# A change to a kernel

A Trainium2 kernel in raw Bass. Each change is traced through the code before it is run; then its result is given, and at the end why.

## The inputs

The reference program's inputs, by name, type and shape:

~~~text
x: float32 [10000, 512]
src: int32 [2500]
dst: int32 [2500]
edge_attr_8: float32 [2500, 8]
edge_weight: float32 [2500]
node_vec: float32 [10000]
L0_gnn_ln_g: float32 [512]
L0_gnn_ln_b: float32 [512]
L0_gnn_Wq: float32 [512, 512]
L0_gnn_bq: float32 [512]
L0_gnn_Wk: float32 [512, 512]
L0_gnn_bk: float32 [512]
L0_gnn_Wv: float32 [512, 512]
L0_gnn_bv: float32 [512]
L0_gnn_W1: float32 [512, 512]
L0_gnn_b1: float32 [512]
L0_gnn_W2: float32 [512, 512]
L0_gnn_b2: float32 [512]
L0_ffn_Wr: float32 [512, 4]
L0_ffn_br: float32 [4]
L0_ffn_Wgate: float32 [4, 512, 4]
L0_ffn_bgate: float32 [4, 4]
L0_ffn_W1: float32 [16, 512, 32]
L0_ffn_W3: float32 [16, 512, 32]
L0_ffn_W2: float32 [16, 32, 512]
L1_gnn_W0_1: float32 [512, 512]
L1_gnn_W1_1: float32 [512, 512]
L1_gnn_b1: float32 [512]
L1_gnn_W0_2: float32 [512, 512]
L1_gnn_W1_2: float32 [512, 512]
L1_gnn_b2: float32 [512]
L1_ffn_router_w: float32 [512, 8]
L1_ffn_w1: float32 [8, 512, 32]
L1_ffn_b1: float32 [8, 32]
L1_ffn_w2: float32 [8, 32, 512]
L1_ffn_b2: float32 [8, 512]
L1_ffn_gamma: float32 [8, 512]
L1_ffn_beta: float32 [8, 512]
~~~

## The kernel

This version passes the check below. Parts that the changes do not touch are left out, as marked.

~~~python
from contextlib import ExitStack
import concourse.bass as bass
from concourse import mybir
F32 = mybir.dt.float32
F32R = mybir.dt.float32r
BF16 = mybir.dt.bfloat16
I32 = mybir.dt.int32
ALU = mybir.AluOpType
ACT = mybir.ActivationFunctionType
X_AXIS = mybir.AxisListType.X
P = 128
D = 512
HALF_P = P // 2
KC = D // P
N = 10000
NG = 20
T = 4
GR = T * P
# ... lines 19 to 27 left out
HEADS = 8
HD = D // HEADS
# ... lines 30 to 32 left out
EXPERTS0 = 16
PER = P // EXPERTS0
XS = 4
SETS = 5
EXPERTS1 = 8
HID1 = 32
LOGITS = 2 * EXPERTS1
# ... lines 40 to 49 left out
def cols(g):
    return slice(0, LAST_COLS if g == NG - 1 else GR)
def hold(eng):
    eng.nop(nofuse=True)
class Steps:
    def __init__(self, eng, sem, base=0):
        self.eng, self.sem, self.base, self.n = eng, sem, base, 0
# ... lines 57 to 60 left out
    def settle(self):
        self.eng.wait_ge(self.sem, self.base + self.n)
    def link(self, ins):
        self(ins)
        self.settle()
class Core:
# ... lines 67 to 70 left out
    def sb(self, name, shape, dt=F32):
        return self.stack.enter_context(self.nc.sbuf_tensor(f"{self.tag}_{name}", shape, dt, side=self.side))
    def ps(self, name):
        return self.stack.enter_context(self.nc.psum_tensor(f"{self.tag}_{name}", [P, D], F32))
    def sem(self, name):
        self.sems.append(self.nc.alloc_semaphore(name=f"{self.tag}_{name}"))
        return self.sems[-1]
# ... lines 78 to 141 left out
QUAD = 32
class Softmax:
# ... lines 144 to 149 left out
        self.mixed = c.sb("mixed", [P, EP], F32R)
# ... lines 151 to 176 left out
    def part(self, v, g, n):
        s, low, up = self.steps, slice(0, P // 2), slice(P // 2, P)
        old, new, scale = self.expo[:, 0, :], self.expo[:, 1, :], self.level[:, 0:GR]
# ... lines 180 to 191 left out
    def high(self, act_, g):
        act_.wait_ge(self.chain, self.STEPS * (g + 1))
        act_.activation(self.mixed[:, g * GR:g * GR + GR], self.expo[:, 1, :], ACT.Copy).then_inc(self.high_made, 1)
    def low(self, v, g):
        v.wait_ge(self.high_made, g + 1)
        for q in (1, 3):
            rows, at = slice(q * QUAD, q * QUAD + QUAD), slice(g * GR, g * GR + GR)
# ... lines 199 to 203 left out
class Early:
# ... lines 205 to 219 left out
    def norm(self, act_, n):
        act_.wait_ge(self.shifted, 2 * n + 2)
        for t in range(T):
            act_.activation(self.x[n][:, t, :], self.x[n][:, t, :], ACT.Identity, bias=self.shift[n][:, t:t + 1],
                            scale=self.gain[n][:, t:t + 1]).then_inc(self.normed, 1)
# ... lines 225 to 248 left out
        k.rows = co.sb("rows", [P, T, D])
# ... lines 250 to 259 left out
def sort_sources(nc, a, k, r, hi, lo, bias, headsel, headsel2):
    with ExitStack() as stack:
# ... lines 262 to 290 left out
        def _(sp):
            sp.dma_start(col["s"][:], a["col_s"]).then_inc(keys_in["s"], 16)
            sp.dma_start(r.row["s"][:], a["key_s"].broadcast_to([P, EP])).then_inc(keys_in["s"], 16)
# ... lines 294 to 304 left out
            sp.dma_start(r.row["d"][:], a["key_d"].broadcast_to([P, EP])).then_inc(keys_in["d"], 16)
# ... lines 306 to 318 left out
        def _(pool):
            pool.iota(numbers[:], pattern=[[2, EP]], base=KEY_BASE + 1, channel_multiplier=0).then_inc(numbered, 1)
            pool.iota(own_numbers[:], pattern=[[2 * P, ET]], base=KEY_BASE, channel_multiplier=2).then_inc(numbered, 1)
# ... lines 322 to 325 left out
            pool.iota(empty_row[:], pattern=[[0, NT]], base=EP, channel_multiplier=1).then_inc(tails_made, 1)
# ... lines 327 to 350 left out
            s.link(pool.affine_select(out=k.ident[:], in_=k.ident[:], compare_op=ALU.not_equal, fill=1.0,
                                      base=0, pattern=[[-1, P]], channel_multiplier=1))
            s.link(pool.affine_select(out=headsel[:], in_=headsel[:], compare_op=ALU.is_ge, fill=0.0, base=0,
                                      pattern=[[P, KC], [-HD, HEADS]], channel_multiplier=1))
            s.link(pool.affine_select(out=headsel[:], in_=headsel[:], compare_op=ALU.is_ge, fill=0.0, base=HD - 1,
                                      pattern=[[-P, KC], [HD, HEADS]], channel_multiplier=-1))
            s.link(pool.affine_select(out=headsel2, in_=headsel2, compare_op=ALU.is_ge, fill=0.0, base=0,
                                      pattern=[[1, D]], channel_multiplier=-HD))
            s.link(pool.affine_select(out=headsel2, in_=headsel2, compare_op=ALU.is_ge, fill=0.0,
                                      base=HD - 1, pattern=[[-1, D]], channel_multiplier=HD))
# ... lines 361 to 364 left out
        def _(v):
# ... lines 366 to 382 left out
            for kc in range(KC):
                v.tensor_copy(b1_wide[:, kc, :], b1_col[:, kc:kc + 1].broadcast_to([P, P])).then_inc(wide_made, 1)
# ... lines 385 to 401 left out
        def _(act_):
# ... lines 403 to 407 left out
            for n in range(3):
                act_.wait_ge(stage_in[n], 16)
                for kc in range(KC):
                    act_.activation(hi[names[n]][:, kc, :], stage[n][:, kc, :], ACT.Copy,
                                    scale=ln_g[:, kc:kc + 1]).then_inc(hi_made, 1)
            act_.wait_ge(split_done, KC)
            act_.wait_ge(bias_done, 1)
            for ic in range(KC):
                act_.wait_ge(w12_done, ic + 1)
                act_.activation(w12[:, ic, :], pw[ic][:], ACT.Copy).then_inc(hi_made, 1)
# ... lines 418 to 438 left out
def project_edges(nc, a, k, stack, r, hi, lo, bias, headsel, headsel2, soft, spreads, value):
    c = Core(nc, stack, "qkv")
    same, rec = k.same, k.rec
    rows, rows_in = r.rows, r.rows_in
# ... lines 443 to 474 left out
        c.sem(n) for n in ("diagonal_made", "diagonal_summed", "flags_ready"))
    slots_out, slots_in = c.sem("slots_out"), c.sem("slots_in")
    repeats_made, repeated, spreads_made, attr_wide = (
        c.sem(n) for n in ("repeats_made", "repeated", "spreads_made", "attr_wide"))
# ... lines 479 to 542 left out
    def statistics0(v, g, x, ts):
        for t in ts:
            v.wait_ge(rows_in[x][t], 16 * g + 16)
            ins = v.bn_stats(st[x][:, t, :], rows[x][:, t, :])
        return ins
    def statistics(v, g, x, first=0):
        s = Steps(v, stats[x], NST * g)
        s.link(statistics0(v, g, x, range(first, T)))
        for t in range(T):
            ins = v.bn_aggr(mv[x][:, t, :], st[x][:, t, :])
# ... lines 553 to 571 left out
    def split_lo(v, g, x, t):
        v.wait_ge(hi_made[x], 4 * g + t + 1)
        v.tensor_tensor(xl[x][:, :, t * P:t * P + P], bank(g, x, t)[:].rearrange("p (c n) -> p c n", n=P),
                        xh[x][:, :, t * P:t * P + P].bitcast(F32), ALU.subtract).then_inc(lo_made[x], 1)
# ... lines 576 to 615 left out
        for cc in range(KC):
# ... lines 617 to 704 left out
    def norm(act_, g, x, t):
        if t == 0:
            act_.wait_ge(stats[x], NST * g + NST)
        act_.activation(rows[x][:, t, :], rows[x][:, t, :], ACT.Identity, bias=shift[x][:, t:t + 1],
                        scale=r2[x][:, t:t + 1]).then_inc(normed[x], 1)
    def split_hi(act_, g, x, t):
        act_.wait_ge(turned[x], 4 * g + t + 1 + 4)
        act_.activation(xh[x][:, :, t * P:t * P + P], bank(g, x, t)[:].rearrange("p (c n) -> p c n", n=P),
                        ACT.Copy).then_inc(hi_made[x], 1)
    @block.scalar
    def _(act_):
        def copy_flags(x, i):
            n = i + EG * "sd".index(x)
            act_.wait_ge(diagonal_summed, n + 1)
            act_.activation(same[x][:, i * GR + 1:(i + 1) * GR + 1], pk[n % 2][:], ACT.Copy).then_inc(flags_ready, 1)
# ... lines 720 to 722 left out
        def w12_split(cc):
            act_.wait_ge(w12_in, 16)
            act_.activation(hi["wq"][:, cc, :], w12[:, cc, :], ACT.Copy).then_inc(w12_high, 1)
# ... lines 726 to 732 left out
        for g in range(EG):
# ... lines 734 to 749 left out
            act_.activation(soft.score[:], p_attr[:], ACT.Copy).then_inc(attr_out, 1)
# ... lines 751 to 857 left out
def aggregate_values(nc, a, k, stack, hi, lo, early, soft, spreads, value):
# ... lines 859 to 867 left out
    spread, weighted, summed, hi_made, lo_made = (c.sem(n) for n in ("spread", "weighted", "summed", "hi_made", "lo_made"))
# ... lines 869 to 872 left out
    def _(v):
        def scan(g, cc):
            n = 4 * g + cc
            v.wait_ge(spread, n + 1)
# ... lines 877 to 881 left out
        def low(g, cc):
            v.wait_ge(hi_made, 4 * g + cc + 1)
            v.tensor_tensor(al[g % 2][:, cc, :], value[:, cc, g * GR + 1:g * GR + GR + 1], ah[g % 2][:, cc, :].bitcast(F32),
                            ALU.subtract).then_inc(lo_made, 1)
# ... lines 886 to 904 left out
        for cc in range(1, KC):
# ... lines 906 to 949 left out
    def _(act_):
        for g in range(EG):
            for cc in range(KC):
# ... lines 953 to 955 left out
                act_.activation(ah[g % 2][:, cc, :], value[:, cc, g * GR + 1:g * GR + GR + 1], ACT.Copy).then_inc(hi_made, 1)
            for n, source, high, _, _ in coming[g - 1:g] if g else ():
                act_.wait_ge(early.weight_in[n], 16)
                for part in range(KC):
                    act_.activation(high[:, part, :], source[:, part, :], ACT.Copy).then_inc(early.weight_high[n], 1)
# ... lines 961 to 983 left out
    def _(pe):
        def spread_weights(g, cc):
# ... lines 986 to 988 left out
            pe.matmul(new[n % 3][:], spreads[0][:, cc * P:cc * P + P], soft.mixed[:, at], start=True, stop=True)
            pe.matmul(old[n % 3][:], spreads[1][:, cc * P:cc * P + P], soft.mixed[:, at], start=True,
                      stop=True).then_inc(spread, 1)
# ... lines 992 to 1000 left out
        for cc in range(KC):
# ... lines 1002 to 1027 left out
def gather_sources(pool, k, stage, source, n):
    pool.indirect_dma_start(k.rows[:, n % T, :], None, source[:, :],
                            bass.IndirectOffsetOnAxis(ap=k.rec["d"][:, n, 0:1], axis=0),
                            bounds_check=NROWS - 1, oob_is_err=False).then_inc(k.rows_in[stage][n % T], 16)
def dense0_phase(nc, a, k, hi, lo, early, w11):
    with ExitStack() as stack:
        c = Core(nc, stack, "d0")
        w = {n: [hi[m], lo[m]] for n, m in (("w1", "wk"), ("w3", "wv"), ("w2", "wq"))}
# ... lines 1036 to 1041 left out
        act_out = c.sb("act_out", [P, 2, GR])
# ... lines 1043 to 1048 left out
        rs = [c.sb("rs0", [P, T]), early.rs1, c.sb("rs2", [P, T])]
        shift = [c.sb("shift0", [P, T]), early.shift1, c.sb("shift2", [P, T])]
# ... lines 1051 to 1073 stand in the diff
        means_made, squares_made = c.sem("means_made"), c.sem("squares_made")
        stats = [c.sem(f"stats{n}") for n in range(3)]
        shift_made = [c.sem(f"shift_made{n}") for n in range(2)]
        dev_made = c.sem("dev_made")
        pow_done = [c.sem(f"pow_done{n}") for n in range(3)]
# ... lines 1079 to 1085 stand in the diff
        route, exp_done, mix_turned, mix_out = (c.sem(n) for n in ("route", "exp_done", "mix_turned", "mix_out"))
        w11_stage = x[1][:].rearrange("p t n -> p (t n)").rearrange("p (c n) -> p c n", c=KC)
# ... lines 1088 to 1094 stand in the diff
            for c_ in range(NG):
                body(0, c_)
        def in_range(i, c_, ahead):
            return not isinstance(i, int) or 0 <= c_ + ahead < NG
        def tile_pairs(rows, b):
            return rows[:].rearrange("p (a b n) -> p a b n", a=2, b=2)[:, :, b, :]
# ... lines 1101 to 1103 left out
        def _(sp):
            sp.sem_inc(y_out[0], 16)
            sp.sem_inc(y_out[1], 16)
            sp.dma_start(rbias[:], a["e_br"].broadcast_to([P, SETS * 4])).then_inc(routed_in, 16)
# ... lines 1108 to 1114 stand in the diff
                for t in range(tiles(g)):
                    sp.wait_ge(y_made, 4 * g + t + 1)
                    sp.dma_start(k.y[ds(g * GR + t * P, P), :], y_place(g, t)).then_inc(y_out[t % 2], 16)
                if in_range(i, c_, XS - 1):
# ... lines 1119 to 1124 stand in the diff
                body(0, c_)
                if c_ == NG - 2:
                    sp.dma_start(w11_stage, chunks(a["g_w11"])).then_inc(w11_in, 16)
# ... lines 1128 to 1134 left out
        def _(pool):
            s = Steps(pool, consts)
            def order_constant():
# ... lines 1138 to 1152 stand in the diff
            def gather(g, t):
                pool.wait_ge(x1_made, 4 * g + t + 1)
                gather_values(pool, k, early, g, t)
            def body(i, c_):
                g = i * XS + c_
                if in_range(i, c_, 1) and g:
                    power(g + 1, 1)
                if in_range(i, c_, 2):
                    power(g + 2, 0)
                if in_range(i, c_, -1):
                    power(g - 1, 2)
                if in_range(i, c_, 3):
# ... lines 1165 to 1174 left out
            pool.sem_inc(pow_done[0], 2)
            pool.sem_inc(pow_done[1], 1)
# ... lines 1177 to 1183 stand in the diff
            pool.iota(own_place[:], pattern=[[P, ET]], base=0, channel_multiplier=1).then_inc(place_made, 1)
            pool.wait_ge(place_made, 1)
# ... lines 1186 to 1193 left out
        def statistics(v, g, u, n, first=0):
            s = Steps(v, stats[n], NSTAT * g)
            for t in range(first, tiles(g)):
                ins = v.bn_stats(st[n][:, t, :], x[u][:, t, :])
            s.link(ins)
            hold(v)
            for t in range(tiles(g)):
                ins = v.bn_aggr(mv[n][:, t, :], st[n][:, t, :])
            s.link(ins)
# ... lines 1203 to 1205 left out
        def _(v):
            v.sem_inc(hidden, 2)
            v.sem_inc(x2_made, 2)
            v.sem_inc(hl_made, 2)
# ... lines 1210 to 1218 stand in the diff
                if in_range(i, c_, -1):
                    v.wait_ge(x0_normed, 4 * g)
# ... lines 1221 to 1231 left out
            def front1_begin(i, c_, t):
                g = i * XS + c_
                if t == 0:
                    v.wait_ge(x1_made, 4 * g + tiles(g) + 4)
                    if in_range(i, c_, -1):
# ... lines 1237 to 1245 left out
            def low(g, n, t):
                bank = turn_bank[t] if g == 0 else ptr
                v.wait_ge(xh_made, 4 * g + t + 1)
                v.tensor_tensor(xl[n][:, :, t * P:t * P + P], bank[:].rearrange("p (c n) -> p c n", n=P),
                                xh[n][:, :, t * P:t * P + P].bitcast(F32), ALU.subtract).then_inc(xl_made, 1)
            def scale_up(g, cc):
                h = act_out[:, cc % 2, cols(g)]
                v.wait_ge(tanh_done, 4 * g + cc + 1)
                v.scalar_tensor_tensor(h, h, 1.0, pa[cc % 2][:, cols(g)], ALU.add, ALU.mult).then_inc(gated, 1)
# ... lines 1255 to 1257 left out
            def scale_gate(g, cc):
                h = act_out[:, cc % 2, cols(g)]
# ... lines 1260 to 1268 stand in the diff
                v.tensor_tensor(x[u][:, t, :], x[u][:, t, :], val[:, t, :], ALU.add).then_inc(x1_made, 1)
            def low_hidden(g, cc):
# ... lines 1271 to 1273 left out
                v.tensor_tensor(hl[:, cc, cols(g)], act_out[:, cc % 2, cols(g)], hh[:, cc, cols(g)].bitcast(F32),
                                ALU.subtract)\
# ... lines 1276 to 1282 left out
            def back_mean(i, c_):
                g = i * XS + c_
                v.wait_ge(x2_made, 4 * g + tiles(g) + 2)
                if in_range(i, c_, -1):
# ... lines 1287 to 1291 left out
            def back_variance(i, c_):
                g = i * XS + c_
                v.wait_ge(squares_made, 4 * g + tiles(g))
                if in_range(i, c_, -1):
# ... lines 1296 to 1302 left out
            def routing(g, between):
                s = Steps(v, route, NROUTE * g)
                def link(ins):
                    s.link(ins)
                    if s.n in between:
                        between[s.n]()
                        s.settle()
                v.wait_ge(logits_turned, g + 1)
                flat = prob[:].rearrange("p (t s) e -> p t (s e)", t=T)
                turned_ = ptr[:, 0:T * HALF_P].rearrange("p (t n) -> p t n", t=T)
                link(v.tensor_tensor(flat, turned_[:, :, 0:SET4], rbias[:].unsqueeze(1).broadcast_to([P, T, SET4]), ALU.add))
                link(v.tensor_tensor(flat, turned_[:, :, SET4:2 * SET4], flat, ALU.add))
                link(v.tensor_reduce(total[:], prob[:], X_AXIS, ALU.max))
                s(v.tensor_tensor(prob[:], prob[:], total[:].unsqueeze(2).broadcast_to([P, NS, 4]), ALU.subtract))
# ... lines 1317 to 1319 left out
                link(v.tensor_tensor(prob[:], prob[:], total[:].unsqueeze(2).broadcast_to([P, NS, 4]), ALU.mult))
                other = prob[:].unsqueeze(2).broadcast_to([P, NS, 4, 4])
                own = prob[:].unsqueeze(3).broadcast_to([P, NS, 4, 4])
                s(v.tensor_tensor(wins[:], other, own, ALU.is_gt))
                link(v.tensor_tensor(ties[:], other, own, ALU.is_equal))
                link(v.tensor_tensor(ties[:], ties[:], before[:].unsqueeze(1).broadcast_to([P, NS, 4, 4]), ALU.mult))
# ... lines 1326 to 1332 left out
                link(v.tensor_tensor(second[:], second[:], total[:].unsqueeze(2).broadcast_to([P, NS, 4]), ALU.mult))
                link(v.tensor_tensor(prob[:], one_hot[:], second[:], ALU.add))
                link(v.tensor_reduce(total[:], prob[:], X_AXIS, ALU.add))
                link(v.tensor_scalar(total[:], total[:], 1e-9, None, ALU.add))
# ... lines 1337 to 1350 stand in the diff
                    half = slice(2 * n, 2 * n + 2)
                    v.wait_ge(w11_high, 1)
                    v.tensor_tensor(w11[1][:, half, :], w11_stage[:, half, :], w11[0][:, half, :].bitcast(F32), ALU.subtract)\
# ... lines 1354 to 1385 left out
            def body(i, c_):
                g, u, u2, n1 = i * XS + c_, c_ % XS, (c_ + 2) % XS, (c_ + 1) % 2
                front, mid, behind = in_range(i, c_, 2), in_range(i, c_, 1), in_range(i, c_, -1)
                if behind:
                    back_mean(i, c_ - 1)
# ... lines 1391 to 1396 stand in the diff
                if mid:
                    low(g + 1, n1, 1)
# ... lines 1399 to 1403 left out
                if g == 0:
                    v.wait_ge(w2_high, 1)
                    v.tensor_tensor(w["w2"][1][:], w2_stage, w["w2"][0][:].bitcast(F32), ALU.subtract).then_inc(w2_low, 1)
                if behind:
                    back_variance(i, c_ - 1)
# ... lines 1409 to 1414 stand in the diff
                if front:
                    add(g + 2, u2, 0)
                    add(g + 2, u2, 1)
                scale_up(g, 2)
# ... lines 1419 to 1424 stand in the diff
                scale_up(g, 3)
                if front:
                    if tiles(g + 2) == T:
                        add(g + 2, u2, 3)
# ... lines 1429 to 1434 stand in the diff
                if mid:
                    def first_back():
# ... lines 1437 to 1447 left out
            v.sem_inc(stats[0], 2 * NSTAT)
            v.sem_inc(stats[1], NSTAT)
            v.sem_inc(shift_made[0], 4)
            v.sem_inc(shift_made[1], 1)
            constants()
            for t in range(T):
# ... lines 1454 to 1463 stand in the diff
            routing(0, {})
            front1(0, 1)
# ... lines 1466 to 1470 left out
        def _(act_):
            def norm0(g, u, t):
                if t == 0:
                    act_.wait_ge(shift_made[0], 2 * g + 2)
                act_.activation(x[u][:, t, :], x[u][:, t, :], ACT.Identity, bias=shift[0][:, t:t + 1],
                                scale=gain[:, t:t + 1]).then_inc(x0_normed, 1)
            def norm1(g, u):
                act_.wait_ge(shift_made[1], g + 1)
                for t in range(tiles(g)):
                    act_.wait_ge(turned, 4 * g + t + 1)
                    act_.activation(xf[:, t, :], x[u][:, t, :], ACT.Identity, bias=shift[1][:, t:t + 1],
                                    scale=rs[1][:, t:t + 1]).then_inc(x1_normed, 1)
                    if g == 0 and t:
                        high(0, 0, t - 1)
            def high(g, n, t):
                bank = turn_bank[t] if g == 0 else ptr
                act_.wait_ge(turned, 4 * g + t + 1 + 4)
                act_.activation(xh[n][:, :, t * P:t * P + P], bank[:].rearrange("p (c n) -> p c n", n=P), ACT.Copy)\
                    .then_inc(xh_made, 1)
            def tanh(g, cc):
                act_.wait_ge(up_done, 4 * g + cc + 1)
                act_.wait_ge(hl_made, 4 * g + cc + 1)
                act_.activation(act_out[:, cc % 2, cols(g)], pa[cc % 2][:, cols(g)], ACT.Tanh, scale=0.5).then_inc(tanh_done, 1)
            def split(g, cc):
                act_.wait_ge(hidden, 4 * g + cc + 1 + 2)
                if cc == 0:
                    act_.wait_ge(down_done, 4 * g + 4)
                act_.activation(hh[:, cc, cols(g)], act_out[:, cc % 2, cols(g)], ACT.Copy).then_inc(hh_made, 1)
            def logits_copy(g):
                act_.wait_ge(logits_done, g + 1)
                for b in range(2):
                    act_.activation(logit_t[pair_rows[b]].rearrange("p (a n) -> p a n", a=2), tile_pairs(ptr, b)[pair_rows[b]],
                                    ACT.Copy).then_inc(logits_out, 1)
            def softmax_exp(g):
                act_.wait_ge(route, NROUTE * g + 4)
# ... lines 1506 to 1514 stand in the diff
                if in_range(i, c_, -1):
                    act_.wait_ge(squares_made, 4 * g)
# ... lines 1517 to 1519 left out
            def finish(g, u, t):
# ... lines 1521 to 1523 left out
                act_.activation(y[:, t % 2, :], x[u][:, t, :], ACT.Identity, bias=shift[2][:, t:t + 1],
                                scale=rs[2][:, t:t + 1]).then_inc(y_made, 1)
            def body(i, c_):
                g, n1 = i * XS + c_, (c_ + 1) % 2
                u, u1, u2 = (c_ - 1) % XS, (c_ + 1) % XS, (c_ + 2) % XS
                front, mid, behind = in_range(i, c_, 2), in_range(i, c_, 1), in_range(i, c_, -1)
# ... lines 1530 to 1577 left out
            act_.activation(w["w2"][0][:], w2_stage, ACT.Copy).then_inc(w2_high, 1)
            bodies(act_, body)
            act_.wait_ge(w11_in, 16)
            act_.activation(w11[0][:], w11_stage, ACT.Copy).then_inc(w11_high, 1)
# ... lines 1582 to 1585 left out
            for t in range(LAST):
# ... lines 1587 to 1589 left out
                act_.activation(y_place(g, t), x[u][:, t, :], ACT.Identity, bias=shift[2][:, t:t + 1],
                                scale=rs[2][:, t:t + 1]).then_inc(y_made, 1)
        @block.tensor
        def _(pe):
# ... lines 1594 to 1607 stand in the diff
            def logits(g, n):
                pe.wait_ge(xl_made, 4 * g + tiles(g))
                for kc in range(KC):
                    pe.matmul(ptr[:, cols(g)], wr[:, kc, :], xh[n][:, kc, cols(g)], start=kc == 0, stop=False, skip_group_check=True)
                    last = pe.matmul(ptr[:, cols(g)], wr[:, kc, :], xl[n][:, kc, cols(g)], start=False, stop=kc == KC - 1,
                                     skip_group_check=True)
                last.then_inc(logits_done, 1)
            def turn_logits(g):
                pe.wait_ge(logits_out, 2 * g + 2)
                for a_ in range(2):
# ... lines 1618 to 1639 stand in the diff
                    pe.wait_ge(w2_low, 1)
                for cc in ccs:
# ... lines 1642 to 1648 left out
            def body(i, c_):
                g, n, n1 = i * XS + c_, c_ % 2, (c_ + 1) % 2
                mid = in_range(i, c_, 1)
                if g == 0:
                    for cc in range(2):
# ... lines 1654 to 1670 stand in the diff
                    if mid:
                        turn(g + 1, 1)
                    up(g, n, 1, "w3", pc, gate_done)
                if mid:
                    turn(g + 1, 2)
                up(g, n, 2, "w1", pa, up_done)
                if mid and tiles(g + 1) == T:
                    turn(g + 1, 3)
                up(g, n, 2, "w3", pc, gate_done)
                up(g, n, 3, "w1", pa, up_done)
                if mid:
                    logits(g + 1, n1)
                up(g, n, 3, "w3", pc, gate_done)
# ... lines 1684 to 1697 left out
class Beside:
# ... lines 1699 to 1702 left out
    def constants(self, pool):
        pass
# ... lines 1705 to 1712 left out
def messages(nc, k, stage, ahead, source, weight, jobs, table, beside, empty_rows=False):
    with ExitStack() as stack:
# ... lines 1715 to 1717 left out
        rows, rows_in = k.rows, k.rows_in[stage]
# ... lines 1719 to 1721 left out
        ptr = [c.ps(f"ptr{n}") for n in range(2)]
        po = [c.ps(f"po{n}") for n in range(2)]
# ... lines 1724 to 1730 left out
        def _(pool):
# ... lines 1732 to 1735 left out
            beside.constants(pool)
            if empty_rows:
# ... lines 1738 to 1741 left out
                for t in range(T):
                    pool.indirect_dma_start(rows[:, t, :], None, table[:, :],
                                            bass.IndirectOffsetOnAxis(ap=k.slot["d"][:, t:t + 1], axis=0),
                                            bounds_check=EP + P - 1, oob_is_err=False).then_inc(k.rows_in[3][t], 16)
        def copy_row(act_, g, t):
# ... lines 1747 to 1750 left out
            act_.activation(out[:, t % 2, :], po[t % 2][:], ACT.Copy).then_inc(row_out, 1)
        @block.scalar
        def _(act_):
            act_.sem_inc(row_out, 2)
            act_.sem_inc(scaled, 4)
            def scale(g, t):
# ... lines 1757 to 1759 left out
            def high(g, t):
                act_.wait_ge(summed, 4 * g + t + 1 + 4)
                act_.wait_ge(done, 4 * g + t + 1)
                act_.activation(sh[:, t % 2, :], sums[:, t, :], ACT.Copy).then_inc(hi_made, 1)
# ... lines 1764 to 1777 left out
            def split_high(n):
                act_.wait_ge(loaded[n], 16 * KC)
                act_.activation(jobs[n][2][:], jobs[n][1][:], ACT.Copy).then_inc(weight_high, 1)
# ... lines 1781 to 1867 left out
def conv_phase(nc, a, k, prep, w11):
    with ExitStack() as stack:
# ... lines 1870 to 1874 left out
        consts, w12_in, w12_high, w12_low = (c.sem(n) for n in ("consts", "w12_in", "w12_high", "w12_low"))
        y_in = [c.sem(f"y_in{t}") for t in range(T)]
        def spread_loads(sp, n):
            prep.loads(sp, n)
            if n == 13:
                sp.dma_start(diag[:], a["diag"]).then_inc(consts, 16)
                for n in range(2):
                    sp.dma_start(bias[n][:], a[f"g_b{n + 1}"].broadcast_to([P, D])).then_inc(consts, 16)
# ... lines 1883 to 1886 left out
        beside.prefetch, beside.late_loads, beside.zeros, beside.constants = spread_loads, load_rows, prep.zeros, prep.constants
# ... lines 1888 to 1977 left out
        def _(v):
            v.sem_inc(summed, 4)
            v.sem_inc(own_made, 2)
            v.wait_ge(consts, 48)
# ... lines 1982 to 2047 left out
        def _(act_):
            def high(g, t, bank, hi, made, ready):
                act_.wait_ge(ready, 4 * g + t + 1)
                act_.activation(hi[:, t % 2, :], bank[t % 2][:], ACT.Copy).then_inc(made, 1)
            def high_y(g, t):
                act_.wait_ge(y_turned, 4 * g + t + 1 + 4)
                act_.activation(yh[:, t % 2, :], pty[t % 2][:], ACT.Copy).then_inc(yh_made, 1)
# ... lines 2055 to 2063 left out
            act_.activation(yh[:, 0, :], pty[0][:], ACT.Copy).then_inc(yh_made, 1)
# ... lines 2065 to 2070 left out
            for n in range(2):
                act_.activation(w11[0][:, 2 * n:2 * n + 2, :], w12_stage[n], ACT.Copy).then_inc(w12_high, 1)
# ... lines 2073 to 2144 left out
def expert_weights(nc, a, k, c, ci, x):
    x.w1, x.w2t = ([c.sb(f"{n}_{h}", [P, KC, FC1 * P], F32R) for h in ("hi", "lo")] for n in ("w1", "w2t"))
# ... lines 2147 to 2153 left out
    x.spread = c.sb("spread", [P, FC1 * P], F32R)
    x.earlier = c.sb("earlier", [P, EXPERTS1, EXPERTS1])
    w1 = ci.sb("w1", [P, KC, FC1 * P])
# ... lines 2157 to 2169 left out
    arrived, chain, consts, turned, gram_done, square_done, zeroed = (
        ci.sem(n) for n in ("arrived", "chain", "consts", "turned", "gram_done", "square_done", "zeroed"))
# ... lines 2172 to 2174 left out
    def loads(sp, n):
        E1 = EXPERTS1
        if n == 8:
            sp.dma_start(w1[:], chunks(a["f_w1"])).then_inc(arrived, 16)
# ... lines 2179 to 2184 left out
        elif n < E1:
            e = n
            at = slice((e % per) * HID1, (e % per + 1) * HID1)
            for t, n in ((b2r, "f_b2"), (gr, "f_gamma")):
                sp.dma_start(t[at, e // per, :], a[n][e:e + 1, :].broadcast_to([HID1, D])).then_inc(arrived, 16)
# ... lines 2190 to 2200 left out
    def constants(pool):
        s = Steps(pool, consts)
        for t, value in ((is_lo, 1.0), (blocks, 1.0), (sp1, 1.0), (sp2, 1.0), (x.earlier, -2.0 ** -120)):
            s(pool.memset(t[:], value))
        s.settle()
        def band(m, base, pattern, mult, width):
            s.link(pool.affine_select(out=m, in_=m, compare_op=ALU.is_ge, fill=0.0, base=base,
                                      pattern=pattern, channel_multiplier=mult))
            s.link(pool.affine_select(out=m, in_=m, compare_op=ALU.is_ge, fill=0.0, base=width - 1 - base,
                                      pattern=[[-q, n] for q, n in pattern], channel_multiplier=-mult))
        band(is_lo[:], -TERMS, [[0, 1]], 1, TERMS)
        band(blocks[:], 0, [[-HID1, per], [0, HID1]], 1, HID1)
        band(sp1[:], 0, [[1, FC1 * P]], -HID1, HID1)
        band(sp2[:], 2 * TERMS * HID1, [[1, FC1 * P]], -HID1, HID1)
        s(pool.affine_select(out=x.earlier[:], in_=x.earlier[:], compare_op=ALU.is_gt, fill=0.0, base=0,
                             pattern=[[1, EXPERTS1], [-1, EXPERTS1]], channel_multiplier=0))
# ... lines 2217 to 2231 left out
    def arithmetic(v, n):
        if n == 0:
            s.eng = v
            v.wait_ge(consts, 14)
# ... lines 2236 to 2323 left out
    programs.loads, programs.zeros, programs.constants = loads, zeros, constants
# ... lines 2325 to 2328 left out
def message2_phase(nc, a, k, keep, prep, w12):
# ... lines 2330 to 2339 left out
    def scales(act_, t):
        act_.wait_ge(first_gains, 1)
        act_.wait_ge(k.y_in[0][t], 16)
        act_.activation(k.x3[0][:, t, :], k.x3[0][:, t, :], ACT.Copy, scale=first_gain[:, t:t + 1]).then_inc(first_scaled, 1)
# ... lines 2344 to 2358 left out
        messages(nc, k, 2, T, k.h, w12, [], k.message2, beside, empty_rows=True)
def dense1_phase(nc, a, k, ex, out):
    with ExitStack() as stack:
# ... lines 2362 to 2373 left out
        base = [c.sb(f"base{n}", [P, T, LOGITS]) for n in range(2)]
# ... lines 2375 to 2387 left out
        parts = c.sb("parts", [P, T, P], F32R)
        coef_t = c.sb("coef_t", [P, GR], F32R)
        pu, pq = ([c.ps(f"{n}{i}") for i in range(2)] for n in ("pu", "pq"))
        ptr, psm, pb, px = (c.ps(n) for n in ("ptr", "psm", "pb", "px"))
        pox, po1 = [pu[0], pb, pq[0], pb], [pu[1], px, pq[1], px]
        NSHIFT, NCOEF, NVAR, NROUTE, EXP_STEP = 5, 8, 4, 10, 2
        consts, first_means = c.sem("consts"), c.sem("first_means")
# ... lines 2395 to 2405 left out
        up_done, hid_made, hh_made, hl_made = (c.sem(n) for n in ("up_done", "hid_made", "hh_made", "hl_made"))
# ... lines 2407 to 2417 left out
        def in_range(i, c_, ahead):
            return not isinstance(i, int) or 0 <= c_ + ahead < NG
# ... lines 2420 to 2487 left out
        def _(act_):
# ... lines 2489 to 2500 left out
            def scale_y(i, c_, t):
# ... lines 2502 to 2505 left out
                act_.activation(x3[u][:, t, :], x3[u][:, t, :], ACT.Copy, scale=gain[:, t:t + 1]).then_inc(affine, 1)
# ... lines 2507 to 2517 left out
            def norm(i, c_, t):
# ... lines 2519 to 2525 left out
                act_.activation(xf[:, t, :], x3[u][:, t, :], ACT.Identity, bias=pair[u][:, t, 1:2],
                                scale=pair[u][:, t, 0:1]).then_inc(normed, 1)
# ... lines 2528 to 2531 left out
            def hidden(g, n, fc):
                act_.wait_ge(up_done, FC1 * g + fc + 1)
                act_.activation(hid[n][:, fc, cols(g)], pu[fc][:, cols(g)], ACT.Relu, bias=ex.b1[:, fc:fc + 1]).then_inc(hid_made, 1)
            def hidden_high(g, n, fc):
                act_.wait_ge(hid_made, FC1 * g + fc + 1)
                act_.activation(hh[:, fc, cols(g)], hid[n][:, fc, cols(g)], ACT.Copy).then_inc(hh_made, 1)
            def weighted_high(g, fc):
                act_.wait_ge(scaled, FC1 * g + fc + 1)
                act_.activation(ch[:, fc, cols(g)], weighted[:, fc, cols(g)], ACT.Copy).then_inc(ch_made, 1)
# ... lines 2541 to 2546 left out
            def softmax_exp(g):
                act_.wait_ge(route, NROUTE * g + EXP_STEP)
                act_.activation(prob[:], prob[:], ACT.Exp).then_inc(exp_done, 1)
            def body(i, c_):
# ... lines 2551 to 2574 left out
                if behind:
                    act_.wait_ge(coef_turned, g)
                    act_.activation(coef_t[:], px[:], ACT.Copy).then_inc(coef_out, 1)
# ... lines 2578 to 2627 left out
        def _(v):
            v.sem_inc(mul_done, 16)
            v.memset(parts[:, :, 3 * TERMS:P].bitcast(F32), 0.0).then_inc(consts, 1)
            v.memset(terms[:, :, TERMS - 1:TERMS], 1.0).then_inc(consts, 1)
            for n in range(2):
                v.memset(base[n][:, :, 0:EXPERTS1], 0.0).then_inc(consts, 1)
                v.memset(place[:, n, :], float(n)).then_inc(consts, 1)
# ... lines 2635 to 2746 left out
            def scale(g, n, fc):
# ... lines 2748 to 2855 left out
        def _(pe):
# ... lines 2857 to 2909 left out
            def spread(g, fc):
                if fc:
                    pe.wait_ge(scaled, FC1 * g + fc)
                else:
                    pe.wait_ge(coef_out, g + 1)
                pe.matmul(pb[:], ex.spread[:, fc * P:fc * P + P], coef_t[:], start=True, stop=True)\
                  .then_inc(spread_done, 1)
# ... lines 2917 to 2983 left out
    def dram(name, shape, dt=F32):
# ... lines 2985 to 2994 left out
        k.ident, k.ones = c.sb("ident", [P, P]), c.sb("ones", [P, P])
# ... lines 2996 to 3070 left out
~~~

## The check

Each version is built for the chip and then run in the instruction-level simulator with its race detector on. The run must end, and the outputs must be finite and agree with the reference within bounds. A version can fail by a data race, a semaphore race, a deadlock, NaN or inf, wrong values, a read of memory that it has not written, or a refusal by the build. The simulator fills memory that was never written with NaN and refuses most reads of bytes that still belong to an earlier tile.

## Change 1, to the kernel above

~~~diff
--- before.py
+++ after.py
@@ -1051,23 +1051,21 @@
         gain = c.sb("gain", [P, T])
         rbias = c.sb("rbias", [P, SETS * 4])
         before = c.sb("before", [P, 4, 4])
-        expert = c.sb("expert", [P, P])
-        expert2 = c.sb("expert2", [P, P])
-        expert_r = c.sb("expert_r", [P, P], F32R)
         NS = T * SETS
         prob, one_hot, second, rank = (c.sb(n, [P, NS, 4]) for n in ("prob", "one_hot", "second", "rank"))
         total = c.sb("total", [P, NS])
         wins, ties = (c.sb(n, [P, NS, 4, 4]) for n in ("wins", "ties"))
-        mix = c.sb("mix", [P, T, EXPERTS0])
-        parts = c.sb("parts", [P, T, HALF_P], F32R)
-        mix_t = c.sb("mix_t", [P, GR], F32R)
+        mix = c.sb("mix", [P, T, QUAD])
+        mix_rows = c.sb("mix_rows", [EXPERTS0, GR])
+        mix_wide = c.sb("mix_wide", [P, GR])
         pa, pc, po = ([c.ps(f"{n}{i}") for i in range(2)] for n in ("pa", "pc", "po"))
-        ptr, pmix = c.ps("ptr"), c.ps("pmix")
+        ptr = c.ps("ptr")
         turn_bank = [ptr, pa[0], pa[1], pc[0]]
         w2_stage = x[XS - 1][:].rearrange("p t n -> p (t n)").rearrange("p (c n) -> p c n", c=KC)
         own_place = c.sb("own_place", [P, ET], I32)
         place_made, slots_out, slots_in = c.sem("place_made"), c.sem("slots_out"), c.sem("slots_in")
-        consts, router_made, expert_made, routed_in = (c.sem(n) for n in ("consts", "router_made", "expert_made", "routed_in"))
+        consts, router_made, routed_in = (c.sem(n) for n in ("consts", "router_made", "routed_in"))
+        mix_in = c.sem("mix_in")
         w2_in, w2_high, w2_low = early.weight_in[2], early.weight_high[2], early.weight_low[2]
         x_in = early.x_in + [c.sem(f"x_in{n}") for n in range(2, XS)]
         y_out = [c.sem(f"y_out{n}") for n in range(2)]
@@ -1079,7 +1077,7 @@
         x0_normed = early.normed
         x1_made, x1_normed, x2_made, y_made = (c.sem(n) for n in ("x1_made", "x1_normed", "x2_made", "y_made"))
         turned, xh_made, xl_made = (c.sem(n) for n in ("turned", "xh_made", "xl_made"))
-        up_done, gate_done, mixed, tanh_done = (c.sem(n) for n in ("up_done", "gate_done", "mixed", "tanh_done"))
+        up_done, gate_done, tanh_done = (c.sem(n) for n in ("up_done", "gate_done", "tanh_done"))
         gated, hidden, hh_made, hl_made = (c.sem(n) for n in ("gated", "hidden", "hh_made", "hl_made"))
         down_done, logits_done, logits_out, logits_turned = (
             c.sem(n) for n in ("down_done", "logits_done", "logits_out", "logits_turned"))
@@ -1088,7 +1086,7 @@
         w11_in, w11_high, w11_low = (c.sem(n) for n in ("w11_in", "w11_high", "w11_low"))
         first_rows = 2
         block = stack.enter_context(nc.Block(no_gpsimd_drain=True))
-        NSTAT, NROUTE = 4, 26
+        NSTAT, NROUTE = 4, 24
         SET4 = SETS * 4
         pair_rows = [slice(0, HALF_P), slice(HALF_P, P)]
         def bodies(eng, body):
@@ -1108,7 +1106,14 @@
             def load(g, u):
                 sp.dma_start(x[u][:], a["x"][ds(g * GR, GR), :].rearrange("(t p) n -> p t n", p=P))\
                   .then_inc(x_in[u], 16)
+            def widen_mix(g):
+                sp.wait_ge(hidden, KC * g + 2)
+                sp.wait_ge(mix_out, T * g + T)
+                rows = mix_rows[:, cols(g)]
+                sp.dma_start(mix_wide[:, cols(g)], rows.unsqueeze(1).broadcast_to([EXPERTS0, PER, rows.shape[1]]))                  .then_inc(mix_in, 16)
             def body(i, c_):
+                if c_ and in_range(i, c_, 0):
+                    widen_mix(i * XS + c_)
                 if not in_range(i, c_, -1):
                     return
                 g = i * XS + c_ - 1
@@ -1119,6 +1124,7 @@
                     load(g + XS, (c_ - 1) % XS)
             sp.dma_start(w2_stage, chunks(a["e_w2"])).then_inc(w2_in, 16)
             load(2, 2)
+            widen_mix(0)
             sp.wait_ge(w2_low, 1)
             load(3, 3)
             for c_ in range(NG):
@@ -1138,15 +1144,6 @@
                 s.link(pool.memset(before[:], 1.0))
                 s(pool.affine_select(out=before[:], in_=before[:], compare_op=ALU.is_gt, fill=0.0, base=0,
                                      pattern=[[1, 4], [-1, 4]], channel_multiplier=0))
-            def constants():
-                s(pool.memset(expert[:], 0.25))
-                s(pool.memset(expert2[:], 0.25))
-                s.settle()
-                for m, off in ((expert, 0), (expert2, P)):
-                    s.link(pool.affine_select(out=m[:], in_=m[:], compare_op=ALU.is_ge, fill=0.0, base=off,
-                                              pattern=[[1, P]], channel_multiplier=-PER))
-                    s.link(pool.affine_select(out=m[:], in_=m[:], compare_op=ALU.is_ge, fill=0.0,
-                                              base=PER - 1 - off, pattern=[[-1, P]], channel_multiplier=PER))
             def power(g, n):
                 pool.wait_ge(stats[n], NSTAT * g + 4 if n < 2 else 2 * g + 1)
                 pool.tensor_tensor(rs[n][:], ve[n][:], k.half_neg[:, 0:T], ALU.pow).then_inc(pow_done[n], 1)
@@ -1177,7 +1174,6 @@
             order_constant()
             for t in range(T):
                 gather(1, t)
-            constants()
             power(1, 1)
             for t in range(T):
                 gather(2, t)
@@ -1210,9 +1206,8 @@
             def constants():
                 for b in range(2):
                     v.memset(wr[:, :, b * HALF_P + 2 * SET4:(b + 1) * HALF_P].bitcast(F32), 0.0).then_inc(router_made, 1)
-                    v.memset(tile_pairs(mix_t, 1 - b)[pair_rows[b]].bitcast(F32), 0.0).then_inc(router_made, 1)
                 v.tensor_copy(wr[:, :, HALF_P:HALF_P + 2 * SET4], wr[:, :, 0:2 * SET4].bitcast(F32)).then_inc(router_made, 1)
-                v.memset(parts[:, :, 2 * EXPERTS0:HALF_P].bitcast(F32), 0.0).then_inc(router_made, 1)
+                v.memset(mix[:, :, EXPERTS0:QUAD], 0.0).then_inc(router_made, 1)
             def front0_begin(i, c_):
                 g = i * XS + c_
                 v.wait_ge(x_in[c_ % XS], i * 16 + 16 * (c_ // XS + 1))
@@ -1260,9 +1255,11 @@
                 v.wait_ge(gated, 8 * g + 2 * cc + 1)
                 v.wait_ge(gate_done, 4 * g + cc + 1)
                 v.tensor_tensor(h, h, pc[cc % 2][:, cols(g)], ALU.mult).then_inc(gated, 1)
+            def scale_mix(g, cc):
+                h = act_out[:, cc % 2, cols(g)]
                 v.wait_ge(gated, 8 * g + 2 * cc + 2)
-                v.wait_ge(mixed, g + 1)
-                v.tensor_tensor(h, h, pmix[:, cols(g)], ALU.mult).then_inc(hidden, 1)
+                v.wait_ge(mix_in, 16 * g + 16)
+                v.tensor_tensor(h, h, mix_wide[:, cols(g)], ALU.mult).then_inc(hidden, 1)
             def add(g, u, t):
                 v.wait_ge(x0_normed, 4 * g + t + 1)
                 v.wait_ge(val_in[t], 16 * g + 16)
@@ -1337,14 +1334,11 @@
                 link(v.reciprocal(total[:], total[:]))
                 link(v.tensor_tensor(prob[:], prob[:], total[:].unsqueeze(2).broadcast_to([P, NS, 4]), ALU.mult))
                 sets = prob[:].rearrange("p (t s) e -> p t s e", t=T)
+                v.wait_ge(mix_turned, g + 1)
                 for t in range(T):
-                    ins = v.tensor_tensor(mix[:, t, :].rearrange("p (s e) -> p s e", e=4), sets[:, t, 1:SETS, :],
+                    ins = v.tensor_tensor(mix[:, t, 0:EXPERTS0].rearrange("p (s e) -> p s e", e=4), sets[:, t, 1:SETS, :],
                                           sets[:, t, 0, :].unsqueeze(2).broadcast_to([P, 4, 4]), ALU.mult)
-                link(ins)
-                v.wait_ge(mix_turned, g + 1)
-                link(v.tensor_copy(parts[:, :, 0:EXPERTS0], mix[:]))
-                s(v.tensor_tensor(parts[:, :, EXPERTS0:2 * EXPERTS0], mix[:], parts[:, :, 0:EXPERTS0].bitcast(F32),
-                                  ALU.subtract))
+                s(ins)
                 assert s.n == NROUTE
             def tail(g, u):
                 def w11_split(n):
@@ -1391,6 +1385,7 @@
                 chunk(g, 0)
                 if mid:
                     low(g + 1, n1, 0)
+                scale_mix(g, 0)
                 low_hidden(g, 0)
                 if front:
                     front0_begin(i, c_ + 2)
@@ -1409,6 +1404,7 @@
                 if front:
                     front0_end(g + 2)
                 scale_gate(g, 1)
+                scale_mix(g, 1)
                 low_hidden(g, 1)
                 if behind:
                     back_end(g - 1)
@@ -1419,6 +1415,7 @@
                 if mid and tiles(g + 1) == T:
                     low(g + 1, n1, 3)
                 scale_gate(g, 2)
+                scale_mix(g, 2)
                 if front:
                     add(g + 2, u2, 2)
                 low_hidden(g, 2)
@@ -1429,6 +1426,7 @@
                     front1_begin(i, c_ + 2, 0)
                     front1_begin(i, c_ + 2, 1)
                 scale_gate(g, 3)
+                scale_mix(g, 3)
                 if front and tiles(g + 2) == T:
                     front1_begin(i, c_ + 2, 2)
                 low_hidden(g, 3)
@@ -1454,10 +1452,7 @@
                 low(0, 0, t)
             for t in range(T):
                 add(1, 1, t)
-            v.wait_ge(consts, 8)
-            v.tensor_tensor(expert_r[:], expert[:], expert2[:], ALU.add).then_inc(expert_made, 1)
-            v.wait_ge(expert_made, 1)
-            v.tensor_copy(expert_r[HALF_P:HALF_P + 2 * EXPERTS0], expert_r[0:2 * EXPERTS0].bitcast(F32)).then_inc(expert_made, 1)
+            v.wait_ge(consts, 2)
             for t in range(T - 1):
                 front1_begin(0, 1, t)
             v.wait_ge(routed_in, 16)
@@ -1506,9 +1501,11 @@
                 act_.activation(prob[:], prob[:], ACT.Exp).then_inc(exp_done, 1)
             def mix_copy(g):
                 act_.wait_ge(mix_turned, g + 2)
-                for b in range(2):
-                    act_.activation(tile_pairs(mix_t, b)[pair_rows[b]], ptr[pair_rows[b], 0:2 * P].rearrange("p (a n) -> p a n", a=2),
-                                    ACT.Copy).then_inc(mix_out, 1)
+                if g:
+                    act_.wait_ge(hidden, KC * g + 2)
+                for t in range(T):
+                    act_.activation(mix_rows[:, t * P:t * P + P], ptr[t * QUAD:t * QUAD + EXPERTS0, 0:P], ACT.Copy, scale=0.25)\
+                        .then_inc(mix_out, 1)
             def squares(i, c_, ts=range(T)):
                 g, u = i * XS + c_, c_ % XS
                 act_.wait_ge(means_made, 2 * g + 1)
@@ -1594,14 +1591,14 @@
             pe.sem_inc(turned, 4)
             pe.sem_inc(down_done, 4)
             pe.sem_inc(mix_turned, 1)
-            pe.wait_ge(router_made, 6)
+            pe.wait_ge(router_made, 4)
             def turn(g, t, first=False):
                 pe.wait_ge(x1_normed, 4 * g + t + 1)
                 bank = turn_bank[t] if first else ptr
                 if t and not first:
                     pe.wait_ge(xl_made, 4 * g + t)
                 elif not first:
-                    pe.wait_ge(mix_out, 2 * g)
+                    pe.wait_ge(mix_out, T * g)
                 for kc in range(KC):
                     last = pe.transpose(bank[:, kc * P:kc * P + P], xf[:, t, kc * P:kc * P + P], k.ident[:])
                 last.then_inc(turned, 1)
@@ -1618,22 +1615,16 @@
                     last = pe.transpose(ptr[:, a_ * P:a_ * P + P], logit_t[:, a_ * P:a_ * P + P], k.ident[:])
                 last.then_inc(logits_turned, 1)
             def up(g, n, cc, name, out, done):
-                if name == "w1":
-                    pe.wait_ge(hidden, 4 * g + cc + 1)
+                if name == "w1" and g + cc > 1:
+                    pe.wait_ge(gated, 8 * g + 2 * cc - 2)
                 sl = slice(cc * P, cc * P + P)
                 for kc in range(KC):
                     last = split3(pe, out[cc % 2][:, cols(g)], (w[name][0][:, kc, sl], w[name][1][:, kc, sl]),
                                   (xh[n][:, kc, cols(g)], xl[n][:, kc, cols(g)]), kc == 0, kc == KC - 1)
                 last.then_inc(done, 1)
-            def spread(g):
-                pe.wait_ge(hidden, KC * g + 2)
-                pe.matmul(pmix[:, cols(g)], expert_r[:], mix_t[:, cols(g)], start=True, stop=True).then_inc(mixed, 1)
             def turn_mix(g):
                 pe.wait_ge(route, NROUTE * g + NROUTE)
-                for a_ in range(2):
-                    last = pe.transpose(ptr[:, a_ * P:a_ * P + P],
-                                        parts[:, 2 * a_:2 * a_ + 2, :].rearrange("p t n -> p (t n)").bitcast(F32), k.ident[:])
-                last.then_inc(mix_turned, 1)
+                pe.transpose(ptr[:, 0:P], mix[:].rearrange("p t n -> p (t n)"), k.ident[:]).then_inc(mix_turned, 1)
             def down(g, t, ccs):
                 sl = slice(t * P, t * P + P)
                 if g == 0 and t == 0:
@@ -1654,17 +1645,12 @@
                         up(0, 0, cc, "w1", pa, up_done)
                         up(0, 0, cc, "w3", pc, gate_done)
                     turn_mix(0)
-                    pe.wait_ge(expert_made, 2)
-                    pe.wait_ge(mix_out, 2)
-                    spread(0)
                     turn(1, 0)
                     turn(1, 1)
                 else:
                     up(g, n, 0, "w1", pa, up_done)
                     turn_mix(g)
                     up(g, n, 0, "w3", pc, gate_done)
-                    pe.wait_ge(mix_out, 2 * g + 2)
-                    spread(g)
                     if mid:
                         turn(g + 1, 0)
                     up(g, n, 1, "w1", pa, up_done)
~~~

### Trace

1. Hunks in order.
- Buffers: `expert`, `expert2`, `expert_r`, `parts`, `mix_t` and bank `pmix` go. `mix` becomes [P, 4, 32]; `mix_rows` [16, 512] and `mix_wide` [P, 512] are new, F32. Semaphore `mix_in` comes; `expert_made` and `mixed` go.
- `NROUTE` 26 to 24.
- SP gains `widen_mix`, called for group 0 before the `w2_low` wait and at the top of bodies 1 to 19.
- Pool loses `constants()`.
- Vector constants: `router_made` now gets 4 increments. `scale_mix` is split from `scale_gate`. Routing ends at `mix`. The `consts` wait is 2.
- ACT `mix_copy`: four copies with scale 0.25, `mix_out` +4.
- PE: `router_made` 4, `mix_out` T*g, `up` waits on `gated`, `spread` is gone, `turn_mix` is one transpose.

2. Space. Per partition, removed: 3*512 + 1024 + 2048 + 256 = 4864 bytes. Added: 512 + 2048 + 2048 = 4608. SBUF shrinks. PSUM holds pa, pc and po (6) plus ptr, 7 banks.

3. Startup counts. `router_made`: two memsets of `wr`, one `tensor_copy`, one memset of `mix[:, :, 16:32]`, which is 4 and meets PE's wait. `consts`: the linked memset and the `affine_select` in `order_constant` make 2. The old 8 was 2 + 2 + 4, so the new count agrees. `before` is complete before `routing(0, {})`.

4. NROUTE. The old tail was `link(ins)`, `link(copy)`, `s(subtract)`, three increments; the new tail is `s(ins)`, one. 26 - 2 = 24, and the assert holds. Exp waits at step 4, which is before the change. The keys of `between` are left out, so whether one was 24 or 25 cannot be seen.

5. Is `mix` complete at PE, with only the last of four `tensor_tensor` instructions counted? The VectorE queue is strict FIFO by the Trainium skill's PSUM page, and the four write disjoint slices, so the last increment follows the others. WAR against the previous transpose: `v.wait_ge(mix_turned, g + 1)` with the initial 1; for g=1 it needs 2, which `turn_mix(0)` supplies. Columns 16:32 come from the memset and are never rewritten, so no NaN enters the transpose.

6. Layout. `mix` flattened is [P, 128], column 32t+e. The transpose puts tile t, expert e at ptr row 32t+e, columns 0:128. `mix_copy` reads `ptr[t*QUAD:t*QUAD+16, 0:P]` into `mix_rows[:, t*P:...]`. Rows start at 0, 32, 64 and 96, output at partition 0. ScalarE may read and write there; operands each have their own start address. The factor 0.25 replaces the 0.25 in `expert`. The copy to column t*128+p matches the group's column order.

7. Widening. The source is [16, 8 (step 0), n], the destination [128, n]. Element order gives p = 8e+j, which is what `channel_multiplier=-PER` built. Dim 0 alone steps partitions and the repeat is on the source side, which the Trainium skill's DMA page permits ("A source may repeat"). Counts agree: 16*8*512 = 128*512. The shapes differ in rank, however; whether the builder accepts equal counts is not shown, and the Trainium skill does not say. For k: 16 and 128 give 16 engines. Descriptors stay far below 65,535. For g=19 both sides use `cols(19)`, and so does the reader.

8. Orders on `mix_rows` and `mix_wide`. `widen_mix(g)` waits `mix_out` 4g+4 (all four copies; the count starts at 0) and `hidden` 4g+2, where the initial 2 makes this all four products of g-1. So overwriting `mix_wide` follows its readers. `scale_mix` waits `mix_in` 16g+16, the full count, with one DMA in flight. `mix_copy(g)`, g>0, waits `hidden` 4g+2; those products waited for DMA g-1, so its read of `mix_rows` is over.

9. `ptr`. `turn(g+1, 0)` waits `mix_out` T(g+1): 4 for group 1, 80 counts in all after group 19. No overwrite precedes a copy. `turn_mix(g)` waits route 24g+24, after Vector's logits reads.

10. `up`. For cc it must follow readers of cc-2: `gated` = 8g+2(cc-2)+2 = 8g+2cc-2. g=0, cc=2 gives 2; g=2, cc=0 gives 14. But `g + cc > 1` skips g=1, cc=0, which needs 6. Does anything else hold PE? No `down` stands in the printed front of the body, so the downs of group 0 end body 0. They consume `hl` of (0,3), made after `hidden` of (0,3), which waited `gated` 8. Their waits are left out, but the data they read requires them, and ACT's `tanh` reads precede `tanh_done` and hence `gated`. Readers of pa[0] and pc[0] are thus finished. Group 0's turn banks pa[0], pa[1] and pc[0] are covered by `logits`' wait `xl_made` 4.

11. Could SP's order deadlock? SP runs widen(c), stores of c-1, load(c+3). ACT's `finish(c-1, 2)` needs a y slot whose store comes after widen(c), which needs `mix_copy(c)`. Finish needs `shift[2]` and `rs[2]`, made from `back_variance`, which Vector issues after `scale_mix(c, 0)`; that already needs `mix_copy(c)`. So the copy must stand earlier on ACT, and no cycle closes there. Routing(c) needs rows of c+1 at most, loaded in body c-2. At startup widen(0) comes after `load(2, 2)`. The stage for w2 is loaded already, and `load(3, 3)` is first needed in body 1, so neither blocks the way to `turn_mix(0)`.

12. Vector order: `scale_mix(g, 0)` now stands after `low(g + 1, n1, 0)`. Low waits `xh_made`, hence ACT's `high(g+1, n1, 0)`. If ACT issued `split(g, 0)` first, split would wait for `hidden`, which now follows low: a cycle. ACT's body is left out. Vector has low before `low_hidden(g, 0)`, the consumer of split, which fits high before split on ACT, but does not prove it. PE's `turn(g+1, 0)` itself needs only `mix_out` and `x1_normed`, not `hidden`.

13. `act_out`. `tanh(g, cc+2)` waits `hl_made`, counted after `scale_mix`. Each `scale_mix` precedes its `low_hidden`: cc 0, 1, 2 and 3 are all present. `scale_mix` waits `gated` 8g+2cc+2 against its own gate product.

14. Removed names. `pmix`, `mixed`, `expert_made` and `parts` occur in no printed line that stays. `hh` and `hl` stay protected by `down_done` 4g+4 in split, not by PE's lost wait on `hidden`.

15. Weighing. No fault follows from the printed lines. The residual risks are the rank mismatch of the DMA (refusal) and ACT's unseen high/split order (deadlock). The riskiest new access is the DMA's rewrite of `mix_wide`, closed by `sp.wait_ge(hidden, KC * g + 2)`. A pass is expected.

Verdict before the run: it passes the check (chance of passing: 77 in 100).

### Result

The version passed the check. It also gave the right result on a Trainium2 chip.

## Why change 1 passed

A near version deadlocked:

~~~text
DeadlockException: Deadlock detected!
simulate(): machine quiescent with 39 timeline(s) still parked — deadlock:
  core 0 I-3880: parked on SemWait { wait: SyncWait { sync_type: semaphore, id: 213, ant_name: Some("early_weight_low2"), wait_mode: sem_ge_imm, wait_value: Some(1), wait_reg: None }, receive_overhead_ns: 0 }
  core 0 I-4166: parked on SemWait { wait: SyncWait { sync_type: semaphore, id: 130, ant_name: Some("d0_stats0"), wait_mode: sem_ge_imm, wait_value: Some(12), wait_reg: None }, receive_overhead_ns: 35 }
[cut]
~~~

From that version to this one:

~~~diff
--- before.py
+++ after.py
@@ -1113,5 +1113,5 @@
                 sp.dma_start(mix_wide[:, cols(g)], rows.unsqueeze(1).broadcast_to([EXPERTS0, PER, rows.shape[1]]))                  .then_inc(mix_in, 16)
             def body(i, c_):
-                if in_range(i, c_, 0):
+                if c_ and in_range(i, c_, 0):
                     widen_mix(i * XS + c_)
                 if not in_range(i, c_, -1):
@@ -1125,4 +1125,5 @@
             sp.dma_start(w2_stage, chunks(a["e_w2"])).then_inc(w2_in, 16)
             load(2, 2)
+            widen_mix(0)
             sp.wait_ge(w2_low, 1)
             load(3, 3)
~~~

The easiest place to break is the order on SP before the first body. `scale_mix(0, 0)` on VectorE waits `v.wait_ge(mix_in, 16 * g + 16)`, which only `widen_mix(0)` supplies. VectorE makes `w2_low` later in the same body, after `scale_mix(g, 0)`. SP itself stops at `sp.wait_ge(w2_low, 1)`. The passing version puts `widen_mix(0)` ahead of that wait, and `if c_ and in_range(i, c_, 0)` keeps body 0 from issuing it again.

The near version issued `widen_mix(0)` only in body 0, behind the wait: SP waits for `w2_low`, VectorE for `mix_in`, and the DMA that would fill `mix_in` is behind SP's wait. Its message fits. I-3880 is parked on `early_weight_low2` at 1; it is likely SP's, though PE waits for it too and the message names no engine. I-4166, on `d0_stats0` at 12, is likely Pool's `power(2, 0)` (4 * 2 + 4), whose statistics VectorE issues after `scale_mix(0, 0)`. The printed part does not show `mix_in`.

The rule comes from the code: a queue blocked at a wait issues nothing behind it. After the start, `sp.wait_ge(hidden, KC * g + 2)` and the full `mix_in` count order the reuse of `mix_wide`.

The trace in hindsight. The forecast was right, but the riskiest point was only grazed. Step 11 asked about SP's order and found `widen(0)` after `load(2, 2)`, yet never set it against `sp.wait_ge(w2_low, 1)` or noted that VectorE makes `w2_low` after `scale_mix(0, 0)`. Step 8 closed the reuse of both buffers correctly.

Step 14 is false: "occur in no printed line that stays". `parts` stays in `dense1_phase` and `soft.mixed` in `spread_weights`; they are other objects, so nothing breaks.

The result settles step 7's doubt about unequal ranks and, for the simulator, step 12's about ACT's order. Steps 10, 11 and 12 rested partly on left-out bodies, step 4 on unseen keys of `between`.

To carry over. When a change adds a DMA to a queue that already waits at startup, check whether the producer of each earlier wait on that queue itself needs the new DMA's semaphore.
